# A change to a kernel

A Trainium2 kernel in Tile. Each change is traced through the code before it is run; then its result is given, and at the end why.

## The inputs

The reference program's inputs, by name, type and shape:

~~~text
L0_attn_x: float32 [16, 512, 128]
L0_attn_wave_w: float32 [16, 128]
L0_attn_wave_b: float32 [16]
L0_attn_kernel_w: float32 [512, 128]
L0_attn_kernel_b: float32 [512]
L0_attn_out_w: float32 [128, 128]
L0_ffn_w12: float32 [8, 512, 128]
L0_ffn_w3: float32 [8, 128, 256]
L0_ffn_gate_w: float32 [8, 128]
L0_c: float32 [16, 128]
L0_wmod: float32 [128, 768]
~~~

## The kernel

This version passes the check below. Parts that the changes do not touch are left out, as marked.

~~~python
from contextlib import ExitStack
import concourse.bass as bass
import concourse.tile as tile
from concourse import mybir
from concourse.masks import make_identity
from concourse._compat import with_exitstack
from concourse.ap import dram_disjoint_views
FP = mybir.dt.float32
BF = mybir.dt.bfloat16
F16 = mybir.dt.float16
I16 = mybir.dt.int16
I32 = mybir.dt.int32
# ... lines 13 to 15 left out
AX = mybir.AxisListType
PSUM = bass.MemoryType.PSUM
B, L, C = 16, 512, 128
H, K = 8, 64
E, FF = 8, 256
P = 128
NT = L // P
BW = 8
NA = L // BW
# ... lines 25 to 31 left out
D = C // H
NQ = H // 2
GB = 4
NG = B // GB
NP = GB // 2
GR = GB * BW
PADB = 5
NSLOT = NA + 1
CL = 33
REG = B * L
MT = 256
# ... lines 43 to 48 stand in the diff
def adaln_kernel(
    ctx: ExitStack,
    tc: tile.TileContext,
    x: bass.AP,
    wave_wT: bass.AP,
    wave_b: bass.AP,
    kernel_wT: bass.AP,
    kernel_b: bass.AP,
    out_wT: bass.AP,
    w12T: bass.AP,
    w3T: bass.AP,
    gate_wT: bass.AP,
    cT: bass.AP,
    wmod: bass.AP,
    pos: bass.AP,
    lower: bass.AP,
    out: bass.AP,
):
    nc = tc.nc
    V, S, G, T = nc.vector, nc.scalar, nc.gpsimd, nc.tensor
    def pool(name, bufs, **kw):
        return ctx.enter_context(tc.tile_pool(name=name, bufs=bufs, **kw))
    const = pool("const", 1)
    dram = pool("dram", 1, space=bass.MemoryType.DRAM)
    ps_v = pool("ps_v", 2, space=PSUM)
    ps_y = pool("ps_y", 1, space=PSUM)
    ps_m = pool("ps_m", 3, space=PSUM)
    big = pool("big", 1)
    wrows = pool("wrows", 4)
    attn_scope = ExitStack()
    work = attn_scope.enter_context(tc.tile_pool(name="work", bufs=2))
    setup_scope = ExitStack()
    setup = setup_scope.enter_context(tc.tile_pool(name="setup", bufs=1))
    def vtile(name):
        return ps_v.tile([P, 2, L], FP, tag="v", name=name)
    def mtile(name):
        return ps_m.tile([P, L], FP, tag="m", name=name)
    def load(name, src, shape, eng=None):
# ... lines 87 to 94 left out
    ET = mybir.EngineType
    IN_ORDER = {ET.PE, ET.Activation, ET.DVE, ET.Pool, ET.SP}
    ordered = ExitStack()
    ordered.enter_context(tc.manual_schedule(engines=IN_ORDER))
    zero = const.tile([P, 193], FP, name="zero")
    G.memset(zero, 0.0)
    ident = const.tile([P, P], FP, name="ident")
# ... lines 102 to 121 left out
    def rstd(rs, var, src):
        t = src.tile(list(rs.shape), FP, tag="t", name="t")
        ve = src.tile(list(rs.shape), FP, tag="ve", name="ve")
        ri, ti, vi = rs.bitcast(I32), t.bitcast(I32), ve.bitcast(I32)
# ... lines 126 to 141 left out
    def modulation(k):
        if k == 0:
            tp = mtile("mtp")[:, 0 : 2 * B].rearrange("p (m b) -> p m b", m=2)
            for m in range(2):
                T.matmul(
                    tp[:, m, :], wm_sb[:, m * C : (m + 1) * C], sc, start=True, stop=True,
                    skip_group_check=True,
# ... lines 149 to 172 left out
    class Work:
        def __init__(self, fn, lag=0, **cost):
            self.fn, self.lag, self.cost = fn, lag, cost
            if "pe" in cost:
                cost["bank"] = 1
    late, paced = [], []
# ... lines 179 to 183 left out
    def flush():
        for fn in late:
            fn()
        late.clear()
    class Group:
# ... lines 189 to 194 left out
        def tiles(self):
            self.hT = big.tile([P, GB, NA, BW], FP, tag="hT", name="hT", bufs=2)
            self.mv = work.tile([P, NP, BW, 2], FP, tag="mv", name="mv", bufs=1)
            self.u = [xins.pop(0) for _ in range(NP)]
            self.bc = []
# ... lines 200 to 208 left out
        def moments(self, p, h):
            st = work.tile([P, 2, 6], FP, tag="st", name="st")
            for k in range(2):
                r = 2 * h + k
                V.bn_stats(st[:, k, :], self.u[p][:, r, :])
                V.bn_aggr(self.mv[:, p, r, :], st[:, k, :])
# ... lines 215 to 220 left out
        def scale(self, p, h, both=False):
            for r in (2 * h, 2 * h + 1):
                if both and r % 2:
                    V.tensor_scalar(
                        self.u[p][:, r, :], self.u[p][:, r, :], self.rs[:, p, r : r + 1],
                        self.nb[:, p, r : r + 1], ALU.mult, ALU.add,
                    )
                    continue
                S.activation(
                    self.u[p][:, r, :], self.u[p][:, r, :], AF.Identity,
                    bias=self.nb[:, p, r : r + 1], scale=self.rs[:, p, r : r + 1],
                )
        def modulate(self, p, h, k, eng=G):
            u = self.u[p][:, h * BW // 2 : (h + 1) * BW // 2]
            eng.tensor_tensor(
                u, u, self.bc[p][:, 1 - k : 2 - k, :].to_broadcast([P, BW // 2, C]),
                (ALU.mult, ALU.add)[k],
            )
# ... lines 239 to 256 left out
        def turn(self, p, h, plain=False):
            hr = BW // 2
            tp = mtile("htp").rearrange("p (r b a) -> p r b a", r=hr, b=2)
            for k in range(hr):
                T.transpose(
                    tp[:, k].rearrange("p b a -> p (b a)"), self.u[p][:, h * hr + k, :], ident
                )
            later(lambda: self.turned_by(tp, p, h, plain))
# ... lines 265 to 331 left out
            def first():
                parts, v = self.parts(o, step), self.pairs(val())
                rest = box["rest"] = work.tile([P, GB * NT, NQ, 2], FP, tag="split", name="rest", bufs=1)
                V.tensor_copy(parts[0], v)
                V.tensor_tensor(rest, v, parts[0], ALU.subtract)
            def second():
                parts, rest = self.parts(o, step), box["rest"]
                V.tensor_copy(parts[1], rest)
                V.tensor_tensor(rest, rest, parts[1], ALU.subtract)
                V.tensor_copy(parts[2], rest)
# ... lines 342 to 406 left out
    kts = [big.tile([P, NSLOT, 2, GR], FP, name=f"kt{k}") for k in range(2)]
# ... lines 408 to 426 left out
        S.activation(ev, kp, AF.Identity, bias=kbc[:, q : q + 1])
# ... lines 428 to 434 left out
        kt = kts[q % 2]
# ... lines 436 to 440 left out
        row = 2 * (PADB + K // 2 + a0 - s1)
# ... lines 442 to 450 left out
    R_RF, R_C, R_L, R_ONE, R_F, NR = 0, 2, 12, 18, 21, 32
# ... lines 452 to 454 left out
    G.iota(pi, pattern=[[0, 1]], base=0, channel_multiplier=1)
    toki = const.tile([P, NT], I32, name="toki")
    G.iota(toki, pattern=[[P, NT]], base=0, channel_multiplier=1)
# ... lines 458 to 461 left out
    def clear(kt):
        kt = kt.rearrange("p s n t -> p (s n t)").rearrange("p (i k) -> p i k", k=NSLOT)
        S.copy(kt, zero[:, 0:NSLOT].unsqueeze(1).to_broadcast([P, 2 * GR, NSLOT]))
# ... lines 465 to 467 left out
    prm = const.tile([P, GB * NT, NQ, NR], BF, name="prm")
# ... lines 469 to 514 left out
    first = Group(0)
# ... lines 516 to 539 left out
    lower_sb = load("lower_sb", lower, [P, E * E])
# ... lines 541 to 548 left out
    two = [(p, h) for p in range(NP) for h in range(2)]
# ... lines 550 to 615 left out
        tp = mtile("tp").bitcast(BF)[:, 0 : 4 * P].rearrange("p (i t) -> p i t", i=4)
# ... lines 617 to 637 left out
    cell = attn_scope.enter_context(tc.tile_pool(name="cell", bufs=2))
    lo_t = dram.tile([E * REG, 2 + C], FP, name="lo_d")
    hi_t = dram.tile([E * REG, 3 * C + 2], FP, name="hi_d")
    yh_t = dram.tile([E * REG, C], FP, name="yh_d")
    views = {}
    for name, t, n in (("lo", lo_t, B * NT), ("hi", hi_t, B * NT), ("yh", yh_t, NTL * MI)):
        views[name] = dram_disjoint_views(t, n)
# ... lines 645 to 656 left out
    G.affine_select(tri, tri, pattern=[[1, P]], compare_op=ALU.is_gt, fill=0.0, base=0, channel_multiplier=-1)
# ... lines 658 to 660 left out
    G.iota(regi, pattern=[[0, 2], [REG, E]], base=0, channel_multiplier=0)
    reg0 = const.tile([P, 2, E], FP, name="reg0")
    V.tensor_copy(reg0, regi)
    run = const.tile([P, 2, E], FP, name="run")
# ... lines 665 to 667 left out
        G.iota(t, pattern=[[step, n]], base=base, channel_multiplier=0)
# ... lines 669 to 673 left out
    kf = counting("kf", NTL, 1, 0)
    rpi = const.tile([P, NT], I32, name="rpi")
    G.iota(rpi, pattern=[[0, TW], [1, MI]], base=0, channel_multiplier=MI)
    rp = const.tile([P, NT], FP, name="rp")
    V.tensor_copy(rp, rpi)
    def load_z(g, q, b):
        zi = cell.tile([P, BW + 1, 2 * D], FP, tag="zi", name="zi", bufs=4)
# ... lines 681 to 696 left out
    class Cells:
# ... lines 698 to 723 left out
                self.new = cell.tile([P, 2, L], I16, tag="nk", name="nk", bufs=3)
                G.tensor_scalar(self.new, n8, 64.0, 64.0, ALU.mult, ALU.add)
        def kernel(self, j):
            kt = kts[self.q % 2]
            if j == 0:
                self.kc = cell.tile([P, 2, L], FP, tag="kc", name="kc", bufs=1)
# ... lines 730 to 738 left out
        def subtract(self, j):
            prev, self.prev = self.prev, self.new
            if j:
                for n in range(2):
                    T.matmul(
                        self.v[:, n, :], negn, prev[:, n, :].bitcast(F16), start=False, stop=True,
                        skip_group_check=True,
                    )
        def taps(self, j):
# ... lines 748 to 752 left out
            xx = cell.tile([P, 2, L], FP, tag="xx", name="xx")
            V.scalar_tensor_tensor(xx, v, TIE + 0.5, w, ALU.add, ALU.mult)
            self.ready.append((r, w, xx))
        def contract(self):
            r, w, xx = self.ready.pop(0)
# ... lines 758 to 766 left out
        def clip_count(self, n):
            b, q, g = 2 * self.p + n, self.q, self.row_group(n)
            N = CL * BW
            ce, ck, kc = mtile("ce")[:, 0:N], mtile("ck")[:, 0:N], mtile("kc")[:, 0:N]
# ... lines 771 to 791 left out
        def clip_weight(self, n):
# ... lines 793 to 795 left out
            wc = cell.tile([P, CL * BW], FP, tag="wc", name="wc")
# ... lines 797 to 807 left out
        def take(self):
            ys = self.ys = cell.tile([P, L], FP, tag="ys", name="ys", bufs=1)
            S.copy(ys, self.y)
        def finish(self, eng=G):
            fp = mtile("fp")
            for n in range(2):
                g = self.row_group(n)
                for o in (32 * n, 64 + 32 * n):
                    T.matmul(
                        fp[o : o + 32], vt[g, I_F, o : o + 32], self.rw[n][g], start=True, stop=True,
                        skip_group_check=True,
                    )
            later(lambda: self.times(fp, eng))
        def times(self, fp, eng):
            fs = cell.tile([P, L], FP, tag="fs", name="fs", bufs=1)
            S.copy(fs, fp)
            yg = self.yg = cell.tile([P, L], FP, tag="yg", name="yg", bufs=2)
            eng.tensor_tensor(yg, self.ys, fs, ALU.mult)
        def keep(self):
            self.y_d = dram.tile([P, L], FP, name=f"y_d{self.gr.g}_{self.q}_{self.p}")
# ... lines 828 to 833 stand in the diff
            self.b0 = gr.g * GB + 2 * cs[0].p
            self.po = [None, None]
        def begin(self):
            self.w = [wrows.tile([P, NT, WROW], FP, tag="wrow", name="wrow") for _ in range(2)]
            self.gb = work.tile([P, 2, C], FP, tag="gb", name="gb", bufs=1)
            self.yl, self.xt = [], []
            for n in range(2):
# ... lines 841 to 843 left out
                self.xt.append(t)
                nc.sync.dma_start(self.gb[:, n, :], mod_d[b : b + 1, 2, :].to_broadcast([P, C]))
                nc.sync.dma_start(
                    self.w[n][:, :, GB2:P_HI], mod_d[b : b + 1, 5:6, :].to_broadcast([P, NT, C])
                )
                self.yl.append([cell.tile([P, L], FP, tag="yl", name="yl", bufs=4) for _ in range(2)])
                for q in range(NQ - 1):
                    self.rows_of(n, q, self.cs[q].y_d)
        def rows_of(self, n, q, src):
            for k in range(2):
                o, i = 64 * (q % 2) + 32 * k, 64 * k + 32 * n
                nc.sync.dma_start(self.yl[n][q // 2][o : o + 32], src[i : i + 32])
        def load_last(self):
            for n in range(2):
                self.rows_of(n, NQ - 1, self.cs[-1].yg)
# ... lines 859 to 861 left out
            self.load_shift()
        def load_shift(self):
            self.bc = []
            for m in range(2):
                b = self.b0 + m
                bc = work.tile([P, 2, C], FP, tag="bc", name="bc2")
# ... lines 868 to 874 stand in the diff
                    T.matmul(
                        po[:, i], self.yl[n][h][:, o : o + P], ow[:, h, :],
                        start=(h == 0), stop=(h == 1), skip_group_check=True,
                    )
            x1 = self.w[n][:, 2 * k : 2 * k + 2, X1:GB2]
            later(
                lambda: V.tensor_tensor(
                    x1, po, self.gb[:, n : n + 1, :].to_broadcast([P, 2, C]), ALU.mult
                )
            )
        def add(self, n, eng=G):
            x1 = self.w[n][:, :, X1:GB2]
            eng.tensor_tensor(x1, x1, self.xt[n], ALU.add)
        def moments(self, n, h):
            if n == h == 0:
                self.mv = work.tile([P, 2 * NT, 2], FP, tag="mv2", name="mv2", bufs=1)
            st = work.tile([P, 2, 6], FP, tag="st", name="st2")
            for k in range(2):
                i = 2 * h + k
                V.bn_stats(st[:, k, :], self.w[n][:, i, X1:GB2])
                V.bn_aggr(self.mv[:, n * NT + i, :], st[:, k, :])
# ... lines 896 to 901 left out
        def scale(self, n, both=False):
            w = self.w[n]
            for i in range(NT):
                k = n * NT + i
                if both and i % 2:
                    V.tensor_scalar(
                        w[:, i, H2:X1], w[:, i, X1:GB2], self.rs[:, k : k + 1],
                        self.nb[:, k : k + 1], ALU.mult, ALU.add,
                    )
                    continue
                S.activation(
                    w[:, i, H2:X1], w[:, i, X1:GB2], AF.Identity, bias=self.nb[:, k : k + 1],
                    scale=self.rs[:, k : k + 1],
                )
        def modulate(self, n, k, eng=G):
            h2, bc = self.w[n][:, :, H2:X1], self.bc[n]
            eng.tensor_tensor(
                h2, h2, bc[:, 1 - k : 2 - k, :].to_broadcast([P, NT, C]), (ALU.mult, ALU.add)[k]
            )
# ... lines 921 to 932 stand in the diff
                )
            if n == 0:
                self.s = work.tile([P, 2 * NT, E], FP, tag="s", name="s", bufs=1)
            later(lambda: S.copy(self.s[:, n * NT : (n + 1) * NT], sp))
        def ranks(self, k):
            n2 = 2 * NT
            full = [P, n2, E, E]
            s = self.s
            if k == 0:
                ge = cell.tile([P, n2 * E * E], FP, tag="ge", name="ge", bufs=1)
                ge = self.ge = ge.rearrange("p (i e f) -> p i e f", i=n2, e=E)
                V.tensor_tensor(
                    ge, s.unsqueeze(2).to_broadcast(full), s.unsqueeze(3).to_broadcast(full), ALU.is_ge
                )
            elif k == 1:
                low = lower_sb.rearrange("p (e f) -> p e f", e=E).unsqueeze(1).to_broadcast(full)
                V.tensor_tensor(self.ge, self.ge, low, ALU.mult)
            elif k == 2:
                row = self.row = work.tile([P, n2, E], FP, tag="row", name="rowsum", bufs=1)
# ... lines 952 to 955 left out
        def pick(self):
            n2, row, col = 2 * NT, self.row, self.col
            full = [P, n2, E]
# ... lines 959 to 963 left out
            V.tensor_reduce(mx, col, AX.X, ALU.max)
            oh = self.oh = work.tile([P, n2, 2, E], FP, tag="oh", name="oh", bufs=1)
            V.tensor_tensor(oh[:, :, 0, :], col, mx.to_broadcast(full), ALU.is_equal)
            V.tensor_tensor(oh[:, :, 1, :], top, oh[:, :, 0, :], ALU.subtract)
        def shares(self):
# ... lines 969 to 972 left out
            V.tensor_tensor(ms, oh, self.s.unsqueeze(2).to_broadcast([P, n2, 2, E]), ALU.mult)
            sc2 = work.tile([P, n2, 2], FP, tag="sc2", name="sc2", bufs=1)
            V.tensor_reduce(sc2, ms, AX.X, ALU.add)
            self.df = work.tile([P, n2, 1], FP, tag="df", name="df", bufs=1)
            V.tensor_tensor(self.df, sc2[:, :, 0:1], sc2[:, :, 1:2], ALU.subtract)
            for n in range(2):
                df, w = self.df[:, n * NT : (n + 1) * NT], self.w[n]
                S.activation(w[:, :, P_LO : P_LO + 1], df, AF.Sigmoid)
# ... lines 981 to 987 stand in the diff
                    for k in range(i + 1):
                        T.matmul(
                            rk[:, o + i * k2 : o + i * k2 + k2], tri if k == i else oneb,
                            ob[:, n * NT + k, :], start=(k == 0), stop=(k == i),
                            skip_group_check=True,
                        )
                for k in range(NT):
                    T.matmul(
                        rk[:, o + NT * k2 : o + NT * k2 + k2], oneb, ob[:, n * NT + k, :],
                        start=(k == 0), stop=(k == NT - 1), skip_group_check=True,
                    )
            m = 2 * (NT + 1) * k2
            self.rk = work.tile([P, m], FP, tag="rk", name="rks", bufs=1)
            later(lambda: S.copy(self.rk, rk[:, 0:m]))
        def places(self, k):
            k2 = 2 * E
            sl, rf = self.ms, run.rearrange("p s e -> p (s e)")
# ... lines 1005 to 1012 left out
            elif k == 2:
# ... lines 1014 to 1016 left out
                self.at = big.tile([P, 2, 2 * NT], I32, tag="at", name="at", bufs=2)
                V.tensor_copy(self.at.rearrange("p s i -> p i s"), pl)
            else:
                for n in range(2):
                    w = self.w[n]
                    V.tensor_scalar(
                        w[:, :, S_HI : S_HI + 1], self.pl[:, n * NT : (n + 1) * NT, 1:2],
                        -float(SKIP), None, ALU.add,
                    )
                    V.tensor_scalar(
                        w[:, :, TOK : TOK + 1], tok.unsqueeze(2), 1.0,
                        float((self.b0 + n) * L - SKIP), ALU.mult, ALU.add,
                    )
        def put(self, k, s):
            name, o, m = (("lo", P_LO, 2 + C), ("hi", H2, 3 * C + 2))[s]
            n, i = divmod(k, NT)
            G.indirect_dma_start(
                views[name][self.b0 * NT + k],
                bass.IndirectOffsetOnAxis(ap=self.at[:, s, k : k + 1], axis=0),
# ... lines 1036 to 1072 stand in the diff
            out += [Work(self.pick, dve=1.1), Work(self.shares, dve=1.0, act=0.8)]
            out += [Work(self.count, 1, pe=1.2, act=0.3)]
            out += [
# ... lines 1076 to 1085 stand in the diff
        t = kts[0].rearrange("p s n t -> p (s n t)")
        wx[0] = t[:, 0 : E * 2 * FF].rearrange("p (e f) -> p e f", e=E)
        nc.sync.dma_start(wx[0], w12T)
    def load_w3():
        t = big.tile([P, GB, NA, BW], FP, tag="hT", name="w3_sb", bufs=2)
        wx[1] = t.rearrange("p b c r -> p (b c r)").rearrange("p (e f) -> p e f", e=E)
# ... lines 1092 to 1146 stand in the diff
    order = [(g, q, p) for g in range(NG) for q in range(NQ) for p in range(NP)]
    order[-3], order[-2] = order[-2], order[-3]
    ENDING = NG * NQ - 2
    cs = [Cells(groups[g], q, p) for g, q, p in order]
    by = dict(zip(order, cs))
    PER = NQ * NP * NS
    total = len(cs) * NS
    class Line:
        def __init__(self):
            self.items, self.last = [], -9
        def step(self, s, room):
            while self.items:
                w = self.items[0]
                if s - self.last < w.lag or any(room[e] <= 0 for e in w.cost):
                    return
                self.items.pop(0)
                w.fn()
                for e, t in w.cost.items():
                    room[e] -= t
                self.last = s
        def drain(self, until=lambda: False):
# ... lines 1168 to 1182 stand in the diff
            putting.drain()
            begun.append(d)
            d.begin()
            if ahead:
                d.load_shift()
# ... lines 1188 to 1194 stand in the diff
        else:
            making.items += [Work(begin)]
        making.items += d.make() + [Work(sort)]
    def between(s):
        u, i = divmod(s, NS)
        c, (g, q, p) = cs[u], order[u]
        t = s % (NP * NS)
        m = g * NQ + q
        more = 0.8 if g == NG - 1 else 0.0
        for e, k in dict(pe=1.2, dve=1.0 if i else 3.2, act=1.8 if i else 1.3, pool=2.1).items():
            k += more
            room[e] = min(room[e] + k, k)
        room["bank"] = 3
        def fixed(fn, **cost):
            fn()
            for e, k in cost.items():
                room[e] -= k
# ... lines 1212 to 1242 left out
        if m + 2 < NG * NQ and t in ts:
            gn, qn = divmod(m + 2, NQ)
            preparing.drain(lambda: groups[gn].turned == 2 * NP)
            fixed(lambda: kernel_values(groups[gn], qn, ts.index(t)), bank=1, pe=0.9, act=0.7)
        if s % PER == 0 and g + 1 < NG:
            preparing.drain()
# ... lines 1249 to 1256 left out
        if u == len(cs) - 2:
            if i == 0:
                making.drain()
                rows_job(g, 0, True)
            elif i == 4:
                begun[-1].load_last()
                making.last = s - 4
        if u == len(cs) - 1:
# ... lines 1265 to 1267 left out
            elif i == 6:
                last.begin()
                last.load_shift()
            room.update(pe=2.0, dve=2.0, act=3.0, pool=4.0)
        lines = (putting, preparing, sorting, making) if g < NG - 1 else (sorting, making, putting)
        for line in lines:
# ... lines 1274 to 1279 stand in the diff
            u, i = divmod(s, NS)
            if s < total:
                if i == 0:
                    cs[u].begin()
                cs[u].values(i)
            if s < 2:
                for k in (2 * s, 2 * s + 1):
                    cs[0].mask(k)
            if s >= 2 and (s - 2) % NS:
                cs[(s - 2) // NS].contract()
            if s < total:
                cs[u].subtract(i)
                cs[u].kernel(i)
# ... lines 1293 to 1311 stand in the diff
    for w in first_taps[14:]:
        w.fn()
    ow = const.tile([P, 2, C], FP, name="ow")
    def load_ow():
        for q in range(NQ):
            src = out_wT[q * 2 * D : (q + 1) * 2 * D, :]
            for k in range(2):
                o = 64 * (q % 2) + 32 * k
# ... lines 1320 to 1436 stand in the diff
    pos = np.zeros((P, NT, NCOL), np.float32)
    jp = np.arange(L)
    j = BW * (jp % NA) + jp // NA
    edge = BW * np.arange(NE) - BW * K // 2
    for i in range(NT):
        tok = (BW * (p % NA) + 2 * i + p // NA)[:, None]
# ... lines 1443 to 1456 left out
):
# ... lines 1458 to 1478 left out
    args = [
        nc.dram_tensor(k, v.shape, mybir.dt.from_np(v.dtype), kind="ExternalInput").ap()
        for k, v in arrays.items()
    ]
    args.append(nc.dram_tensor("out_0", (B, L, C), FP, kind="ExternalOutput").ap())
# ... lines 1484 to 1487 left out
~~~

## The check

Each version is built for the chip and then run in the instruction-level simulator with its race detector on. The run must end, and the outputs must be finite and agree with the reference within bounds. A version can fail by a data race, a semaphore race, a deadlock, NaN or inf, wrong values, a read of memory that it has not written, or a refusal by the build. The simulator fills memory that was never written with NaN and refuses most reads of bytes that still belong to an earlier tile. Tile gives a tile its slot at its first write; tiles of one tag take their slots in the order in which the code first writes them, while other ready work may be reordered; a deadlock over slots is found when the kernel is built.

## Change 1, to the kernel above

~~~diff
--- before.py
+++ after.py
@@ -43,6 +43,7 @@
 MI = MT // P
 TW = 2
 NTL = B * L // MT + E - 2
+EARLY = 18
 SKIP = 2 * E * REG
 SUB = 2.0 ** 18
 @with_exitstack
@@ -828,6 +829,9 @@
             nc.sync.dma_start(self.y_d, self.yg)
     P_LO, S_HI, H2, X1, GB2, P_HI, TOK = 0, 1, 2, 2 + C, 2 + 2 * C, 2 + 3 * C, 3 + 3 * C
     WROW = 4 + 3 * C
+    tail = []
+    def dtile(name):
+        return ps_y.tile([P, L], FP, tag="y", name=name) if tail else mtile(name)
     class Dispatch:
         def __init__(self, gr, cs):
             self.cs = cs
@@ -868,7 +872,7 @@
                 nc.sync.dma_start(bc, mod_d[b : b + 1, 3:5, :].to_broadcast([P, 2, C]))
                 self.bc.append(bc)
         def multiply(self, n, k):
-            po = mtile("po")[:, 0 : 2 * C].rearrange("p (i d) -> p i d", i=2)
+            po = dtile("po")[:, 0 : 2 * C].rearrange("p (i d) -> p i d", i=2)
             for i in range(2):
                 for h in range(2):
                     o = (2 * k + i) * P
@@ -921,12 +925,12 @@
         def transpose(self, n):
             if n == 0:
                 self.hT = work.tile([P, 2, L], FP, tag="h2T", name="h2T", bufs=1)
-            tp = mtile("ntp").rearrange("p (i t) -> p i t", i=NT)
+            tp = dtile("ntp").rearrange("p (i t) -> p i t", i=NT)
             for i in range(NT):
                 T.transpose(tp[:, i, :], self.w[n][:, i, H2:X1], ident)
             later(lambda: S.copy(self.hT[:, n, :], tp.rearrange("p i t -> p (i t)")))
         def scores(self, n):
-            sp = mtile("sp")[:, 0 : NT * E].rearrange("p (i e) -> p i e", e=E)
+            sp = dtile("sp")[:, 0 : NT * E].rearrange("p (i e) -> p i e", e=E)
             for i in range(NT):
                 T.matmul(
                     sp[:, i, :], self.hT[:, n, i * P : (i + 1) * P], gt_sb, start=True, stop=True
@@ -981,7 +985,7 @@
                 S.activation(w[:, :, P_HI : P_HI + 1], df, AF.Sigmoid, scale=-1.0)
         def count(self):
             ob, k2 = self.ob, 2 * E
-            rk = mtile("rk")
+            rk = dtile("rk")
             for n in range(2):
                 o = n * (NT + 1) * k2
                 for i in range(NT):
@@ -1036,37 +1040,34 @@
                 self.w[n][:, i, o : o + m], None,
             )
         def make(self, last=False):
-            e = V if last else G
+            e, k = (V, "dve") if last else (G, "pool")
+            t = (0.7, 0.7) if last else (1.1, 1.1)
             def two(f, lag=0, **cost):
                 return [Work(lambda: f(0), lag, **cost), Work(lambda: f(1), 0, **cost)]
             root = []
             out = [
-                Work(lambda n=n, k=k: self.multiply(n, k), 6 * int(n == k == 0), pe=0.8, dve=0.4)
+                Work(lambda n=n, k=k: self.multiply(n, k), 0 if last else 6 * int(n == k == 0), pe=0.8, dve=0.4)
                 for n in range(2) for k in range(2)
             ]
-            out += [Work(lambda: self.add(0, e), 1, pool=1.1), Work(lambda: self.add(1, e), pool=1.1)]
+            out += [Work(lambda n=n: self.add(n, e), 1 - n, **{k: t[0]}) for n in range(2)]
             out += [
-                Work(lambda n=n, h=h: self.moments(n, h), int(n == h == 0), dve=0.9)
+                Work(lambda n=n, h=h: self.moments(n, h), int(n == h == 0 and not last), dve=0.9)
                 for n in range(2) for h in range(2)
             ]
             out += [Work(lambda: root.extend(self.root()))]
             out += [Work(lambda: [root.pop(0)() for _ in range(4)], dve=0.9) for _ in range(3)]
             out += [Work(self.shift, dve=0.2)]
-            if last:
-                for n in range(2):
-                    out += [Work(lambda n=n: self.scale(n, True))]
-                    out += [Work(lambda n=n, k=k: self.modulate(n, k, e)) for k in range(2)]
-                    out += [Work(lambda n=n: self.transpose(n)), Work(lambda n=n: self.scores(n))]
-                return out
             out += two(self.scale, 1, act=1.2)
-            for k in range(2):
-                out += two(lambda n, k=k: self.modulate(n, k, e), 1 - k, pool=1.1)
+            for m in range(2):
+                out += [
+                    Work(lambda n=n, m=m: self.modulate(n, m, e), (1 - m) * (not n), **{k: t[1]})
+                    for n in range(2)
+                ]
             return out
-        def sort(self, last=False):
+        def sort(self):
             out = []
-            if not last:
-                out += [Work(lambda n=n: self.transpose(n), 1 - n, pe=0.7, act=0.6) for n in range(2)]
-                out += [Work(lambda n=n: self.scores(n), 1 - n, pe=0.6, act=0.2) for n in range(2)]
+            out += [Work(lambda n=n: self.transpose(n), 1 - n, pe=0.7, act=0.6) for n in range(2)]
+            out += [Work(lambda n=n: self.scores(n), 1 - n, pe=0.6, act=0.2) for n in range(2)]
             out += [
                 Work(lambda k=k: self.ranks(k), int(k == 0), dve=(0.7, 0.7, 0.7, 1.0)[k]) for k in range(4)
             ]
@@ -1076,10 +1077,10 @@
                 Work(lambda k=k: self.places(k), int(k == 0), dve=(0.5, 0.5, 0.9, 0.8)[k]) for k in range(4)
             ]
             return out
-        def puts(self):
+        def puts(self, which=(0, 1)):
             return [
                 Work(lambda k=k, s=s: self.put(k, s), int(k == s == 0), pool=1.3)
-                for s in range(2) for k in range(2 * NT)
+                for s in which for k in range(2 * NT)
             ]
     wx = {}
     def load_w12():
@@ -1092,55 +1093,101 @@
         nc.sync.dma_start(wx[1], w3T.rearrange("p e n c -> p e (n c)"))
     tab = const.tile([P, 2, 2, NTL], I32, name="tab")
     sk = const.tile([P, 2, NTL], FP, name="sk")
+    used = const.tile([P, 2, E], FP, name="used")
+    def whole(t, cnt, plus):
+        ti = const.tile(list(cnt.shape), I32, name="ti")
+        V.tensor_scalar(ti, cnt, plus, None, ALU.add)
+        V.tensor_scalar(ti, ti, 8, None, ALU.arith_shift_right)
+        V.tensor_copy(t, ti)
+    area = []
+    def table_tile(name, n):
+        if area:
+            o, area[1] = area[1], area[1] + n
+            return area[0][:, o : o + n]
+        return cell.tile([P, BW + 1, 2 * D], FP, tag="zi", name=name, bufs=4).rearrange("p a b -> p (a b)")[:, 0:n]
+    def ends_of(t, n):
+        upto = const.tile([P, n, E], FP, name=f"upto{n}")
+        sq = table_tile("sq", n * E * E).rearrange("p (s e f) -> p s e f", s=n, e=E)
+        low = lower_sb.rearrange("p (e f) -> p e f", e=E).unsqueeze(1).to_broadcast([P, n, E, E])
+        V.tensor_tensor(sq, t.unsqueeze(2).to_broadcast([P, n, E, E]), low, ALU.mult)
+        V.tensor_reduce(upto, sq, AX.X, ALU.add)
+        V.tensor_tensor(upto, upto, t, ALU.add)
+        return upto
+    def regions(upto, o, n):
+        full = [P, n, E - 1]
+        past = table_tile("past", n * (E - 1)).rearrange("p (k e) -> p k e", e=E - 1)
+        V.tensor_tensor(
+            past, upto[:, 0 : E - 1].unsqueeze(1).to_broadcast(full),
+            kf[:, 0:n].unsqueeze(2).to_broadcast(full), ALU.is_le,
+        )
+        ef = table_tile("ef", n)
+        V.tensor_reduce(ef, past, AX.X, ALU.add)
+        def sums(out, by):
+            pm = table_tile("pm", n * (E - 1)).rearrange("p (k e) -> p k e", e=E - 1)
+            V.tensor_tensor(pm, past, by.unsqueeze(1).to_broadcast(full), ALU.mult)
+            V.tensor_reduce(out, pm, AX.X, ALU.add)
+        return ef, sums
+    def early_table():
+        fl = const.tile([P, 1, E], FP, name="fl")
+        box = {}
+        def first():
+            area.extend([cell.tile([P, 2 * NT * E * E], FP, tag="ge", name="ge", bufs=1), 0])
+            V.memset(used, 0.0)
+            cnt = const.tile([P, 1, E], FP, name="cnta")
+            V.tensor_tensor(cnt, run[:, 0:1], reg0[:, 0:1], ALU.subtract)
+            whole(fl, cnt, 0.0)
+        def second():
+            upto = box["upto"] = ends_of(fl, 1)
+            here = used[:, 0:1]
+            V.tensor_tensor(here, fl, upto, ALU.subtract)
+            V.tensor_scalar(here, here, float(EARLY), 0.0, ALU.add, ALU.max)
+            V.tensor_tensor(here, here, fl, ALU.min)
+        def third():
+            ef, sums = regions(box["upto"][:, 0], 0, EARLY)
+            bs = sk[:, 0, 0:EARLY]
+            sums(bs, fl[:, 0, 0 : E - 1])
+            V.tensor_tensor(bs, kf[:, 0:EARLY], bs, ALU.subtract)
+            V.tensor_scalar(bs, bs, float(MT), None, ALU.mult)
+            V.scalar_tensor_tensor(bs, ef, float(REG), bs, ALU.mult, ALU.add)
+            V.tensor_copy(tab[:, 0, 0, 0:EARLY], bs)
+            V.tensor_copy(tab[:, 0, 1, 0:EARLY], ef)
+            V.memset(bs, 0.0)
+            area.clear()
+        return [Work(first, dve=0.9), Work(second, dve=1.2), Work(third, dve=2.0)]
     def tile_table():
-        def small(name, shape, dt=FP):
-            n = 1
-            for k in shape[1:]:
-                n *= k
-            tag = dict(past="w", pm="xx").get(name, "yg")
-            t = cell.tile([P, L if tag == "yg" else 2 * L], dt, tag=tag, name=name) if n > 64 else const.tile(shape, dt, name=name)
-            return t[:, 0:n].rearrange(
-                *{3: ("p (a b) -> p a b",), 4: ("p (a b c) -> p a b c",)}[len(shape)],
-                **dict(zip("abc", shape[1:-1])),
-            ) if n > 64 else t
-        cnt = small("cnt", [P, 2, E])
-        V.tensor_tensor(cnt, run, reg0, ALU.subtract)
-        tli = small("tli", [P, 2, E], I32)
-        V.tensor_scalar(tli, cnt, float(MT - 1), None, ALU.add)
-        V.tensor_scalar(tli, tli, 8, None, ALU.arith_shift_right)
-        tl = small("tl", [P, 2, E])
-        V.tensor_copy(tl, tli)
-        sq = small("sq", [P, 2, E, E])
-        low = lower_sb.rearrange("p (e f) -> p e f", e=E).unsqueeze(1).to_broadcast([P, 2, E, E])
-        V.tensor_tensor(sq, tl.unsqueeze(2).to_broadcast([P, 2, E, E]), low, ALU.mult)
-        upto = small("upto", [P, 2, E])
-        V.tensor_reduce(upto, sq, AX.X, ALU.add)
-        V.tensor_tensor(upto, upto, tl, ALU.add)
-        dc = small("dc", [P, 2, E - 1])
-        V.tensor_tensor(dc, cnt[:, :, 1:E], cnt[:, :, 0 : E - 1], ALU.subtract)
-        full = [P, 2, NTL, E - 1]
-        past = small("past", full)
-        V.tensor_tensor(
-            past, upto[:, :, 0 : E - 1].unsqueeze(2).to_broadcast(full),
-            kf.unsqueeze(1).unsqueeze(3).to_broadcast(full), ALU.is_le,
-        )
-        ef = small("ef", [P, 2, NTL])
-        V.tensor_reduce(ef, past, AX.X, ALU.add)
-        pm = small("pm", full)
-        V.tensor_tensor(pm, past, tl[:, :, 0 : E - 1].unsqueeze(2).to_broadcast(full), ALU.mult)
-        V.tensor_reduce(sk, pm, AX.X, ALU.add)
-        V.tensor_tensor(sk, kf.unsqueeze(1).to_broadcast([P, 2, NTL]), sk, ALU.subtract)
-        V.tensor_scalar(sk, sk, float(MT), None, ALU.mult)
-        V.tensor_tensor(pm, past, dc.unsqueeze(2).to_broadcast(full), ALU.mult)
-        bs = small("bs", [P, 2, NTL])
-        V.tensor_reduce(bs, pm, AX.X, ALU.add)
-        V.tensor_tensor(bs, bs, cnt[:, :, 0:1].to_broadcast([P, 2, NTL]), ALU.add)
-        V.tensor_scalar(bs, bs, -float(MT), 0.0, ALU.add, ALU.max)
-        V.tensor_tensor(bs, bs, sk, ALU.min)
-        V.tensor_tensor(sk, sk, bs, ALU.subtract)
-        V.scalar_tensor_tensor(bs, ef, float(REG), bs, ALU.mult, ALU.add)
-        V.tensor_copy(tab[:, :, 0, :], bs)
-        V.tensor_copy(tab[:, :, 1, :], ef)
+        cnt = const.tile([P, 2, E], FP, name="cnt")
+        tl = const.tile([P, 2, E], FP, name="tl")
+        dt = const.tile([P, 2, E - 1], FP, name="dt")
+        dc = const.tile([P, 2, E - 1], FP, name="dc")
+        box = {}
+        def first():
+            V.tensor_tensor(cnt, run, reg0, ALU.subtract)
+            whole(tl, cnt, float(MT - 1))
+            V.tensor_tensor(tl, tl, used, ALU.subtract)
+            V.tensor_tensor(dc, cnt[:, :, 1:E], cnt[:, :, 0 : E - 1], ALU.subtract)
+        def second():
+            box["upto"] = ends_of(tl, 2)
+            V.tensor_tensor(dt, tl[:, :, 0 : E - 1], used[:, :, 0 : E - 1], ALU.add)
+            V.tensor_tensor(dt, dt, used[:, :, 1:E], ALU.subtract)
+        def tiles(s):
+            o = (EARLY, 0)[s]
+            n = NTL - o
+            sks = sk[:, s, o:NTL]
+            ef, sums = regions(box["upto"][:, s], o, n)
+            sums(sks, dt[:, s])
+            V.tensor_tensor(sks, kf[:, 0:n], sks, ALU.subtract)
+            V.tensor_scalar(sks, sks, used[:, s, 0:1], float(MT), ALU.add, ALU.mult)
+            bs = table_tile("bs", n)
+            sums(bs, dc[:, s])
+            V.tensor_scalar(bs, bs, cnt[:, s, 0:1], -float(MT), ALU.add, ALU.add)
+            V.scalar_tensor_tensor(bs, bs, 0.0, sks, ALU.max, ALU.min)
+            V.tensor_tensor(sks, sks, bs, ALU.subtract)
+            V.scalar_tensor_tensor(bs, ef, float(REG), bs, ALU.mult, ALU.add)
+            V.tensor_copy(tab[:, s, 0, o:NTL], bs)
+            V.tensor_copy(tab[:, s, 1, o:NTL], ef)
+        return [Work(first, dve=1.1), Work(second, dve=1.1)] + [
+            Work(lambda s=s: tiles(s), dve=3.0) for s in range(2)
+        ]
     filling = fill(lo_t, 2 + C) + fill(hi_t, 3 * C + 2) + fill(yh_t, C)
     NS = BW + 1
     groups = [first] + [Group(g) for g in range(1, NG)]
@@ -1168,15 +1215,15 @@
             while self.items and not until():
                 self.items.pop(0).fn()
                 flush()
-    preparing, making, sorting, putting = Line(), Line(), Line(), Line()
+    preparing, making, sorting, putting, far = (Line() for _ in range(5))
     room = dict(bank=0, pe=0.0, dve=0.0, act=0.0, pool=0.0)
-    begun, put_out = [], []
+    begun, put_done = [], []
     last = Dispatch(groups[-1], [by[NG - 1, q, NP - 1] for q in range(NQ)])
     def rows_job(g, p, ahead=False):
         d = Dispatch(groups[g], [by[g, q, p] for q in range(NQ)])
         def begin():
             n = len(begun) - 1
-            making_done = lambda: len(put_out) >= n
+            making_done = lambda: len(put_done) >= n
             sorting.drain(making_done)
             if not making_done():
                 raise AssertionError
@@ -1188,7 +1235,15 @@
             else:
                 d.load_rest()
         def sort():
-            sorting.items += d.sort() + [Work(lambda: (putting.items.extend(d.puts()), put_out.append(d)))]
+            sorting.items += d.sort()
+            if (g, p) == (NG - 2, NP - 1):
+                sorting.items += early_table()
+            def goes():
+                putting.items.extend(d.puts((0,) if ahead else (0, 1)))
+                if ahead:
+                    far.items.extend(d.puts((1,)))
+                put_done.append(d)
+            sorting.items += [Work(goes)]
         if ahead:
             begin()
             making.last = 10 * total
@@ -1274,6 +1329,158 @@
             line.step(s, room)
         if s % PER == PER - 1:
             preparing.drain()
+    lo, after = {}, []
+    out_v = dram_disjoint_views(out, NTL * MI)
+    def front(ph, k):
+        width = (2 + C, 3 * C + 2)[ph]
+        t = dict(ph=ph, k=k, wc=[], at=[])
+        row = t["row"] = (
+            after[0].tile([P, NT, width], FP, tag="row1", name="row1", bufs=6) if ph else lo["row"][k % 4]
+        )
+        for n in range(TW):
+            at = nc.sync.value_load(
+                tab[0:1, ph, 0, TW * k + n : TW * k + n + 1], min_val=0, max_val=E * REG - MT
+            )
+            t["at"].append(at)
+            nc.sync.dma_start(
+                row[:, MI * n : MI * n + MI], (lo_t, hi_t)[ph][bass.ds(at, MT), :].rearrange("(p i) w -> p i w", i=MI)
+            )
+        return t
+    def load_lo(t):
+        yl = t["yl"] = after[0].tile([P, NT, C], FP, tag="yl", name="yl2", bufs=3)
+        for n, at in enumerate(t["at"]):
+            nc.sync.dma_start(
+                yl[:, MI * n : MI * n + MI], yh_t[bass.ds(at, MT), :].rearrange("(p i) w -> p i w", i=MI)
+            )
+    def weights(t):
+        for n in range(TW):
+            k = TW * t["k"] + n
+            e = S.value_load(tab[0:1, t["ph"], 1, k : k + 1], min_val=0, max_val=E - 1)
+            wc = lo["wc"][k % (3 * TW)]
+            S.copy(wc[:, 0 : 2 * FF], wx[0][:, bass.ds(e, 1), :].rearrange("p o f -> p (o f)"))
+            S.copy(wc[:, 2 * FF :], wx[1][:, bass.ds(e, 1), :].rearrange("p o f -> p (o f)"))
+            t["wc"].append(wc)
+    def turn(t):
+        o = H2 if t["ph"] == 0 else 0
+        tp = mtile("ntp").rearrange("p (i t) -> p i t", i=NT)
+        for i in range(NT):
+            T.transpose(tp[:, i, :], t["row"][:, i, o : o + C], ident)
+        t["hT"] = after[0].tile([P, NT * P], FP, tag="h2", name="h2") if t["ph"] else lo["x"][t["k"] % 2][:, 0]
+        S.copy(t["hT"], tp.rearrange("p i t -> p (i t)"))
+    def hidden(t, n):
+        hT = t["hT"]
+        if n == 0:
+            t["hid"] = after[0].tile([P, 2, NT * P], FP, tag="hid", name="hid") if t["ph"] else lo["hid"][t["k"] % 2]
+        hp = vtile("hp")
+        for m in range(2):
+            o = m * FF + n * P
+            for w in range(TW):
+                here = slice(MT * w, MT * w + MT)
+                T.matmul(
+                    hp[:, m, here], t["wc"][w][:, o : o + P], hT[:, here], start=True, stop=True,
+                    skip_group_check=True,
+                )
+        sl = after[0].tile([P, NT * P], FP, tag="fs", name="sl") if t["ph"] else lo["x"][n][:, 1]
+        S.activation(sl, hp[:, 0, :], AF.Silu)
+        V.tensor_tensor(t["hid"][:, n, :], sl, hp[:, 1, :], ALU.mult)
+    def output(t):
+        hid = t["hid"]
+        po = t["po"] = mtile("po").rearrange("p (i d) -> p i d", i=NT)
+        for i in range(NT):
+            for n in range(FF // P):
+                o = 2 * FF + n * C
+                T.matmul(
+                    po[:, i, :], hid[:, n, i * P : (i + 1) * P], t["wc"][i // MI][:, o : o + C],
+                    start=(n == 0), stop=(n == FF // P - 1),
+                )
+    def puts_out(t):
+        ph, k, row, po = (t[n] for n in ("ph", "k", "row", "po"))
+        c0, c1 = ((P_LO, S_HI), (P_HI - H2, TOK - H2))[ph]
+        full = [P, NT, C]
+        o = after[0].tile(full, FP, tag="o", name="o", bufs=3) if ph else lo["o"][k % 3]
+        V.tensor_tensor(o, po, row[:, :, c0 : c0 + 1].to_broadcast(full), ALU.mult)
+        sk_ = lo["skp"][k % 2]
+        for n in range(TW):
+            here = slice(MI * n, MI * n + MI)
+            V.tensor_scalar(
+                sk_[:, here], rp[:, here].unsqueeze(2), sk[:, ph, TW * k + n : TW * k + n + 1],
+                float(SKIP), ALU.is_lt, ALU.mult,
+            )
+        at = lo["at"][k % 4]
+        V.scalar_tensor_tensor(
+            at, row[:, :, c1 : c1 + 1], float(SKIP), sk_, ALU.add, ALU.add
+        )
+        if ph:
+            V.tensor_tensor(o, o, t["yl"], ALU.add)
+            V.tensor_tensor(o, o, row[:, :, GB2 - H2 : P_HI - H2], ALU.mult)
+            V.tensor_tensor(o, o, row[:, :, X1 - H2 : GB2 - H2], ALU.add)
+        for i in range(NT):
+            dst = out_v[k * NT + i].rearrange("b l d -> (b l) d") if ph else views["yh"][k * NT + i]
+            G.indirect_dma_start(
+                dst, bass.IndirectOffsetOnAxis(ap=at[:, i, :], axis=0), o[:, i, :], None,
+                bounds_check=(E * REG - 1, B * L - 1)[ph], oob_is_err=False,
+            )
+    def buffers():
+        h, kt = groups[-1].hT.rearrange("p b c r -> p (b c r)"), kts[1].rearrange("p s n t -> p (s n t)")
+        last_pr = prm.rearrange("p t q r -> p (t q r)").bitcast(FP)
+        kc = cell.tile([P, 2, L], FP, tag="kc", name="rowa", bufs=1).rearrange("p n l -> p (n l)")
+        m, wide = NT * (2 + C), 2 * FF + FF // P * C
+        lo["row"] = [
+            t.rearrange("p (i w) -> p i w", i=NT) for t in [h[:, m * n : m * n + m] for n in range(3)] + [kc[:, 0:m]]
+        ]
+        lo["wc"] = [kt[:, wide * n : wide * n + wide] for n in range(5)] + [last_pr[:, 0:wide]]
+        lo["x"] = [cell.tile([P, 2, L], FP, tag="xx", name="xa") for _ in range(2)]
+        lo["hid"] = [cell.tile([P, 2, L], FP, tag="w", name="hida") for _ in range(2)]
+        lo["o"] = [
+            cell.tile([P, 2, L], I16, tag="nk", name="oa", bufs=3).rearrange("p n l -> p (n l)").bitcast(FP).rearrange(
+                "p (i d) -> p i d", i=NT)
+            for _ in range(3)
+        ]
+        lo["skp"] = [const.tile([P, NT, 1], FP, name=f"skp{n}") for n in range(2)]
+        lo["at"] = [const.tile([P, NT, 1], I32, name=f"to{n}") for n in range(4)]
+    def experts(tiles, side=lambda: None):
+        tiles, rows = list(tiles), []
+        def fetch():
+            if tiles:
+                rows.append(front(*tiles.pop(0)))
+        fetch()
+        fetch()
+        cur, old = rows.pop(0), None
+        weights(cur)
+        turn(cur)
+        while cur or old:
+            fetch()
+            nxt = rows.pop(0) if rows else None
+            if cur:
+                if cur["ph"]:
+                    load_lo(cur)
+                hidden(cur, 0)
+            if nxt:
+                turn(nxt)
+                weights(nxt)
+            side()
+            if old:
+                output(old)
+            if cur:
+                hidden(cur, 1)
+            if old:
+                puts_out(old)
+            side()
+            cur, old = nxt, cur
+    step = [total + 2]
+    def beside_early():
+        flush()
+        for e, k in dict(pe=0.8, dve=2.0, act=1.2, pool=1.3).items():
+            room[e] = min(room[e] + k, k)
+        room["bank"] = 1
+        for line in (sorting, making, putting):
+            line.step(step[0], room)
+        step[0] += 1
+    def beside_rest():
+        room["pool"] = min(room["pool"] + 1.3, 1.3)
+        room["bank"] = 1
+        far.step(step[0], room)
+        step[0] += 1
     def attention():
         paced.append(True)
         for s in range(total + 2):
@@ -1293,19 +1500,27 @@
                 flush()
                 between(s)
                 cs[u].taps(i)
-        flush()
-        paced.clear()
         cs[-1].take()
         cs[-1].finish(V)
-        making.drain()
-        sorting.drain()
+        flush()
         last.load_last()
-        putting.drain()
-        for w in last.make(True) + last.sort(True):
-            w.fn()
-        for w in last.puts():
-            w.fn()
-        tile_table()
+        buffers()
+        tail.append(True)
+        making.last = -9
+        making.items += last.make(True) + [Work(
+            lambda: sorting.items.extend(last.sort() + tile_table() + [Work(
+                lambda: (putting.items.extend(last.puts((0,))), far.items.extend(last.puts((1,))))
+            )])
+        )]
+        experts([(0, k) for k in range(EARLY // TW)], beside_early)
+        for line in (making, sorting, putting):
+            line.drain()
+        paced.clear()
+        experts([(0, k) for k in range(EARLY // TW, NTL // TW)], beside_rest)
+        far.drain()
+        attn_scope.close()
+        after.append(pool("moe", 2))
+        experts([(1, k) for k in range(NTL // TW)])
     cs[0].load()
     first.store(0, (1, NQ))
     first.store(1)
@@ -1320,117 +1535,6 @@
                 nc.sync.dma_start(ow[o : o + 32, q // 2, :], src)
     attention()
     ordered.close()
-    attn_scope.close()
-    moe = pool("moe", 2)
-    out_v = dram_disjoint_views(out, NTL * MI)
-    def front(ph, k):
-        width = (2 + C, 3 * C + 2)[ph]
-        t = dict(ph=ph, k=k, wc=[], at=[])
-        row = t["row"] = moe.tile([P, NT, width], FP, tag=f"row{ph}", name=f"row{ph}", bufs=(4, 6)[ph])
-        for n in range(TW):
-            at = nc.sync.value_load(
-                tab[0:1, ph, 0, TW * k + n : TW * k + n + 1], min_val=0, max_val=E * REG - MT
-            )
-            t["at"].append(at)
-            nc.sync.dma_start(
-                row[:, MI * n : MI * n + MI], (lo_t, hi_t)[ph][bass.ds(at, MT), :].rearrange("(p i) w -> p i w", i=MI)
-            )
-        return t
-    def load_lo(t):
-        yl = t["yl"] = moe.tile([P, NT, C], FP, tag="yl", name="yl2", bufs=3)
-        for n, at in enumerate(t["at"]):
-            nc.sync.dma_start(
-                yl[:, MI * n : MI * n + MI], yh_t[bass.ds(at, MT), :].rearrange("(p i) w -> p i w", i=MI)
-            )
-    def weights(t):
-        for n in range(TW):
-            k = TW * t["k"] + n
-            e = S.value_load(tab[0:1, t["ph"], 1, k : k + 1], min_val=0, max_val=E - 1)
-            wc = moe.tile([P, 2 * FF + FF // P * C], FP, tag="wcp", name="wcp", bufs=3 * TW)
-            S.copy(wc[:, 0 : 2 * FF], wx[0][:, bass.ds(e, 1), :].rearrange("p o f -> p (o f)"))
-            S.copy(wc[:, 2 * FF :], wx[1][:, bass.ds(e, 1), :].rearrange("p o f -> p (o f)"))
-            t["wc"].append(wc)
-    def turn(t):
-        o = H2 if t["ph"] == 0 else 0
-        tp = mtile("ntp").rearrange("p (i t) -> p i t", i=NT)
-        for i in range(NT):
-            T.transpose(tp[:, i, :], t["row"][:, i, o : o + C], ident)
-        t["hT"] = moe.tile([P, NT * P], FP, tag="h2", name="h2")
-        S.copy(t["hT"], tp.rearrange("p i t -> p (i t)"))
-    def hidden(t, n):
-        hT = t["hT"]
-        if n == 0:
-            t["hid"] = moe.tile([P, 2, NT * P], FP, tag="hid", name="hid")
-        hp = vtile("hp")
-        for m in range(2):
-            o = m * FF + n * P
-            for w in range(TW):
-                here = slice(MT * w, MT * w + MT)
-                T.matmul(
-                    hp[:, m, here], t["wc"][w][:, o : o + P], hT[:, here], start=True, stop=True,
-                    skip_group_check=True,
-                )
-        sl = moe.tile([P, NT * P], FP, tag="fs", name="sl")
-        S.activation(sl, hp[:, 0, :], AF.Silu)
-        V.tensor_tensor(t["hid"][:, n, :], sl, hp[:, 1, :], ALU.mult)
-    def output(t):
-        hid = t["hid"]
-        po = t["po"] = mtile("po").rearrange("p (i d) -> p i d", i=NT)
-        for i in range(NT):
-            for n in range(FF // P):
-                o = 2 * FF + n * C
-                T.matmul(
-                    po[:, i, :], hid[:, n, i * P : (i + 1) * P], t["wc"][i // MI][:, o : o + C],
-                    start=(n == 0), stop=(n == FF // P - 1),
-                )
-    def put_out(t):
-        ph, k, row, po = (t[n] for n in ("ph", "k", "row", "po"))
-        c0, c1 = ((P_LO, S_HI), (P_HI - H2, TOK - H2))[ph]
-        full = [P, NT, C]
-        o = moe.tile(full, FP, tag="o", name="o", bufs=3)
-        V.tensor_tensor(o, po, row[:, :, c0 : c0 + 1].to_broadcast(full), ALU.mult)
-        sk_ = moe.tile([P, NT, 1], FP, tag="skp", name="skp")
-        for n in range(TW):
-            here = slice(MI * n, MI * n + MI)
-            V.tensor_scalar(
-                sk_[:, here], rp[:, here].unsqueeze(2), sk[:, ph, TW * k + n : TW * k + n + 1],
-                float(SKIP), ALU.is_lt, ALU.mult,
-            )
-        at = moe.tile([P, NT, 1], I32, tag="to", name="to", bufs=4)
-        V.scalar_tensor_tensor(
-            at, row[:, :, c1 : c1 + 1], float(SKIP), sk_, ALU.add, ALU.add
-        )
-        if ph:
-            V.tensor_tensor(o, o, t["yl"], ALU.add)
-            V.tensor_tensor(o, o, row[:, :, GB2 - H2 : P_HI - H2], ALU.mult)
-            V.tensor_tensor(o, o, row[:, :, X1 - H2 : GB2 - H2], ALU.add)
-        for i in range(NT):
-            dst = out_v[k * NT + i].rearrange("b l d -> (b l) d") if ph else views["yh"][k * NT + i]
-            G.indirect_dma_start(
-                dst, bass.IndirectOffsetOnAxis(ap=at[:, i, :], axis=0), o[:, i, :], None,
-                bounds_check=(E * REG - 1, B * L - 1)[ph], oob_is_err=False,
-            )
-    tiles = [(ph, k) for ph in range(2) for k in range(NTL // TW)]
-    with tc.manual_schedule(engines={ET.PE, ET.Activation, ET.DVE, ET.Pool, ET.SP}):
-        cur, old = front(*tiles[0]), None
-        weights(cur)
-        turn(cur)
-        for n in range(len(tiles) + 1):
-            nxt = front(*tiles[n + 1]) if n + 1 < len(tiles) else None
-            if cur:
-                if cur["ph"]:
-                    load_lo(cur)
-                hidden(cur, 0)
-            if nxt:
-                turn(nxt)
-                weights(nxt)
-            if old:
-                output(old)
-            if cur:
-                hidden(cur, 1)
-            if old:
-                put_out(old)
-            cur, old = nxt, cur
 def _tables():
     import numpy as np
     p = np.arange(P)
~~~

### Trace

1. Hunks in order.
- `EARLY = 18`.
- `tail` and `dtile`: Dispatch PSUM moves from tag "m" to the one ps_y bank, tag "y", once `tail` is set.
- `make`, `sort`, `puts`: costs, lags, and a split by half.
- Table code: `used`, `whole`, `table_tile` (tag "ge" area, or "zi"), `early_table`, a staged `tile_table`.
- A fifth line `far`; `put_out` becomes `put_done`; `early_table` goes into the sort of (NG-2, NP-1).
- The expert code moves inside the ordered scope. `buffers()` reuses hT, kts[1], prm and tags kc, xx, w, nk. `experts` runs three times, with side work beside the first two.
- End of `attention`: `take` and `finish` now precede `flush()`.

2. Is 18 early tiles sound? The early table reads `run` after six dispatches, 12*512 = 6144 rows, which is 24 tiles of 256. `NTL` = 32 + 6 = 38 matches seven non-empty regions per half (31 + 7). Seven remainders summing to a multiple of 256 give at most 6*256, so the full tiles number at least 24 - 6 = 18. `used = min(max(fl - upto + 18, 0), fl)` then sums to 18. The constant fits exactly, granted the seven-region reading that `NTL` implies.

3. Late table arithmetic. `dt_e = tl_e + used_e - used_{e+1}` and the added `used[:, s, 0:1]` telescope to sks = (k - sum of tl below e + used_e)*256. For a region's first late tile that is the first row not done early. `bs` is cnt_e - 256, clamped to [0, sks]; `sk` is the difference, so rows already done are skipped. Early `sk` is memset to 0 because those tiles are full. For s=1 `used` is 0, which gives the old formula.

4. Sizes of table scratch. The early area is 2*4*64 = 512 floats; sq 64, past 126, ef 18 and pm 126 make 334. A "zi" tile is 9*32 = 288 floats; sq 128, and past for n=38 is 266. Four slots: first writes go past, ef, pm, second pm, bs. The second pm takes the fourth slot while past is still read. bs is written by the reduce, after past has its last reader, so even a strict rotation has no cycle. `area.clear()` precedes `tile_table`.

5. `buffers()` sizes. hT: 4*64*8 = 2048 floats against 3*520. kc: 1024 against 520. kts[1]: 65*2*32 = 4160 against 5*768 = 3840. prm: 2048 bf16 = 1024 floats against 768. nk: 1024 int16 = 512 floats against 4*128. All fit. kts[0] holds w12; the swapped order leaves cs[-2] (q=2) on kts[0] and cs[-1] on kts[1], and `weights` first writes kts[1] after cs[-1]. The calls of `load_w12` and `load_w3` are in left-out lines.

6. Ring reuse in `experts`. At cur = k the code fetches k+2, turns k+1 and still holds k-1. Rows mod 4 are four distinct values. Weights need 2*3 = 6 entries, index mod 6: distinct. `x[k%2][:, 0]`, `hid[k%2]` and `o[k%3]` are written only after the readers of their previous use in program order. Middle trip k=4: rows 3,0,1,2. Last early trip: cur is None, old = 8. The second call starts at k=9, row 1, whose earlier user k=5 is finished. Reuse is of the same tile objects, so dependency tracking orders it.

7. PSUM. ps_v 4 banks, ps_y 1, ps_m 3 make 8. Experts use at most two "m" tiles (turn and po). Side work is limited by `room["bank"] = 1` per step, and `beside_early` starts with `flush()`, so one "y" tile is pending at most.

8. Does `finish` before `flush()` starve tag "m"? Pending closures come from `between(total-1)`, since the loop's flush stands under `if s < total`. Sort works there are two transposes, then lag 1, so two pending tiles plus fp are three. The left-out fixed work of that step cannot be counted. Evictions sit on another engine and depend only on older matmuls, so a wait there would still resolve.

9. Does `Line.drain` run a reader ahead of its pending eviction? It does `self.items.pop(0).fn()` and then `flush()`, and nothing flushes between the last `beside_early` and the drains. Harmful stops are after scores(1), because ranks(0) reads `self.s`, or after `count`, where the next item is places(0). There are 10 trips * 2 = 20 side steps. With an empty sorting line: multiplies at 1-4, adds at 5, root and shift end at 8, scales 9 and 10, modulates 11-12, transposes 13-14, scores 15-16, ranks from 17, shares 19, count 20. That would be a bad stop.

10. The sorting line is not empty, however. Dispatch 6 starts its multiplies late in u = len-2 at the soonest (lag 6 after `making.last = s - 4`). Running the costs puts its transposes near the last attention step. Then its scores take side steps 1-2, ranks and pick 3-4, count 6, places 7, and they block the last multiplies by bank or dve. The fourth multiply lands near step 10, a shift of 6. Step 20 then ends after transpose(1), and the drained scores(0) reads `hT[:, 0]`, copied one step earlier. A shift of 4 would end on scores(1). Fixed costs in left-out lines decide the exact step, so this stays a possibility.

11. Puts before early reads. `front` reads `lo_t` rows of dispatches 0 to 5. Dispatch 5's puts are queued after `early_table`. With pool room 4.0 per step in the last cell, 16 puts at 1.3 take four steps and finish near i=3 or 4, before `experts`. Later puts by dispatches 6 and 7 follow the reads in program order through views of the same tile, and touch rows above the full tiles.

12. `far` holds the high halves of dispatches 6 and 7. wrow has 4 buffers (two dispatches) and `at` has 2, so both stay live. `far.drain()` precedes `attn_scope.close()` and phase 1. `sorting.drain` and `putting.drain` precede the second `experts`, so tab columns 18 to 37 and the low puts exist. `lo["wc"]`, `skp` and `at` live in big or const and survive the close.

13. Operands. Each VectorE table op uses SBUF fp32 with immediates or a [P,1] pointer; GpSimd touches no PSUM, since `add` and `modulate` read SBUF. Phase 1 pools open after attention memory is freed; const growth is small.

14. Weighing. No fault is certain on the printed lines. The riskiest new access is places(0) or ranks(0) at the head of `sorting.drain()` with an eviction still pending; by the running count it is closed by the `flush()` opening `beside_early`, the stop falling after a transpose. The early `lo_t` reads are covered by the exact bound of 18. The forecast is a pass, with that drain as the main doubt; if it fails there, it would be by a read of unwritten or stale bytes.

Verdict before the run: it passes the check (chance of passing: 70 in 100).

### Result

The version passed the check. It also gave the right result on a Trainium2 chip.

## Why change 1 passed

A near version deadlocked:

~~~text
DeadlockException: Deadlock detected!
Tile sq_10312 (needed by I-10313, InstTensorTensor from kernel.py::1108) is waiting for a slot of tag 'zi' of pool 'cell' (bufs=4); all of that tag's slots are held by zi_10290, zi_10295, zi_9934, zi_9939.
Tile kc_10344 (needed by I-10349, InstMatmult from kernel.py::780) is waiting for a slot of tag 'm' of pool 'ps_m' (bufs=3); all of that tag's slots are held by ce_10342, ck_10343, fp_10285.
If the tiles on a line above must be live at the same time, raise bufs= for their tag or give some of them another tag.
  line 1582, in kernel: with tile.TileContext(nc) as tc:
~~~

From that version to this one:

~~~diff
--- before.py
+++ after.py
@@ -1100,5 +1100,9 @@
         V.tensor_scalar(ti, ti, 8, None, ALU.arith_shift_right)
         V.tensor_copy(t, ti)
+    area = []
     def table_tile(name, n):
+        if area:
+            o, area[1] = area[1], area[1] + n
+            return area[0][:, o : o + n]
         return cell.tile([P, BW + 1, 2 * D], FP, tag="zi", name=name, bufs=4).rearrange("p a b -> p (a b)")[:, 0:n]
     def ends_of(t, n):
@@ -1128,4 +1132,5 @@
         box = {}
         def first():
+            area.extend([cell.tile([P, 2 * NT * E * E], FP, tag="ge", name="ge", bufs=1), 0])
             V.memset(used, 0.0)
             cnt = const.tile([P, 1, E], FP, name="cnta")
@@ -1148,4 +1153,5 @@
             V.tensor_copy(tab[:, 0, 1, 0:EARLY], ef)
             V.memset(bs, 0.0)
+            area.clear()
         return [Work(first, dve=0.9), Work(second, dve=1.2), Work(third, dve=2.0)]
     def tile_table():
~~~

The place most easily broken is the scratch of `early_table`, which runs while attention cells still use tag "zi". In the near version `table_tile` always took tag "zi" (`bufs=4`). Its message says that `sq_10312` waits for a slot, and that the four are held by `zi_10290`, `zi_10295`, `zi_9934` and `zi_9939`. These are `load_z` tiles. Likely their remaining readers stand behind the `sq` write in the fixed order. The second line of the message, `kc_10344` waiting behind `ce_10342`, `ck_10343` and `fp_10285`, is likely the same stall reaching tag "m".

Here `first` runs `area.extend([cell.tile([P, 2 * NT * E * E], FP, tag="ge", ...), 0])`, and `table_tile` cuts slices from it: 64 + 126 + 18 + 126 = 334 of 512 floats, with no "zi" slot. "ge" has one buffer, but its printed user, `ranks`, is queued on the same line `sorting`: the sixth dispatch's before `first`, the next one's after `third`. `area.clear()` then sends `tile_table` back to "zi", and it is queued only after the attention loop.

The rule comes from the message and the code: a tile needs a free slot at its first write, and under `tc.manual_schedule`, when all of that tag's slots are held, the release that is to free one must not stand behind that write.

The trace in hindsight. The forecast was right, but the trace missed the deciding risk. Step 4 sized the "ge" area (334 of 512) and never asked who holds "zi" or "ge" while `early_table` runs.

Step 13 is false: "Each VectorE table op uses SBUF fp32". `whole` adds into and shifts the I32 tile `ti`, and the `tab` copies write I32.

The counts in steps 2 to 7 hold when recomputed, as does step 9's empty-line schedule ending with `count` at 20.

Step 11 is also wrong that the puts of dispatches 6 and 7 "follow the reads in program order". `beside_early` steps `putting` between the fetches of `experts`. By step 10's own count, `places(0)` of dispatch 6 runs at side step 7, and `front` fetches the last early tile only before side step 13. Some of those puts then stand ahead of early reads, and what keeps them apart is that they touch rows above the full tiles.

Steps 8, 10 and the rest of 11 rest on left-out costs and lines. Step 14's closing of the drain doubt rests on step 10's guess. The passing run settles, for this schedule, that no bad stop, slot deadlock or early row read occurs.

To carry over. When a change runs helper code earlier, beside work still in flight under a fixed order, list for each pool tag that it borrows the tiles then holding slots, and, when all of that tag's slots are held, check that the release that is to free one does not stand behind its first write. Fitting by size is not enough.
